# Adaptive-norm RWKV time mixing followed by a routed mixture-of-experts feed-forward

A Trainium2 kernel in raw Bass, and a series of changes to it. Each change is traced through the code, then its result is given.

The kernel cuts the 4 × 1024 tokens into 8 chunks of 512, two per batch, and gives each engine its own instruction queue with explicit semaphores. The sync engine loads and stores chunks, and GpSimd computes the inverse deviations of both norms and builds gate-scaled weights. The scalar engine normalises and evaluates exponentials, and the tensor engine transposes and multiplies into eight single-bank PSUM tensors. The vector engine runs the scans over time, the expert routing, the gate products and the residual adds. A prologue prepares modulation columns, turned weights, gates and the first chunk; the queues then run short loops over chunks in which cumulative semaphore counts, computed from the chunk number, order every hand-over.

## The inputs

The reference program's inputs, by name, type and shape:

~~~text
L0_attn_x: float32 [4, 1024, 256]
L0_attn_Wk: float32 [256, 256]
L0_attn_bk: float32 [256]
L0_attn_Wv: float32 [256, 256]
L0_attn_bv: float32 [256]
L0_attn_Wr: float32 [256, 256]
L0_attn_br: float32 [256]
L0_attn_Wo: float32 [256, 256]
L0_attn_bo: float32 [256]
L0_attn_tmk: float32 [1, 1, 256]
L0_attn_tmv: float32 [1, 1, 256]
L0_attn_tmr: float32 [1, 1, 256]
L0_attn_time_decay: float32 [256]
L0_attn_time_first: float32 [256]
L0_ffn_gate_w: float32 [8, 256]
L0_ffn_Wg: float32 [8, 256, 64]
L0_ffn_Wu: float32 [8, 256, 64]
L0_ffn_Wd: float32 [8, 64, 256]
L0_ffn_sWg: float32 [256, 128]
L0_ffn_sWu: float32 [256, 128]
L0_ffn_sWd: float32 [128, 256]
L0_c: float32 [4, 256]
L0_wmod: float32 [256, 1536]
~~~

## The kernel

This version passes the check below. Parts that the changes do not touch are left out, as marked.

~~~python
from collections import namedtuple
from contextlib import ExitStack
import concourse.bass as bass
from concourse import mybir
ALU = mybir.AluOpType
ACT = mybir.ActivationFunctionType
AX = mybir.AxisListType
F32 = mybir.dt.float32
F32R = mybir.dt.float32r
P = 128
B, T, H = 4, 1024, 256
KH = H // P
CH = 512
TT = CH // P
NC = B * T // CH
E, M = 8, 64
NP = E * M // P
NB = NP + 1
EPS = 1e-5
START = -1e30
K, V, R, O = range(4)
EXP_SET = "natural_log_exp_and_others"
SILU_SET = "silu_and_others"
Chunk = namedtuple("Chunk", "n batch half")
def chunk(n):
    return Chunk(n, n // 2, n % 2)
def chunk_in_loop(i, offset):
    return Chunk(2 * i + offset, i + offset // 2, offset % 2)
def adaln_rwkv_moe(nc, x, vectors, Wk, Wv, Wr, Wo, bo, gate_w, Wg, Wu, Wd, sWg, sWu, sWd, wmod, out):
    x_chunks = x.rearrange("b (g t p) h -> (b g) p t h", t=TT, p=P)
    out_chunks = out.rearrange("b (g t p) h -> (b g) p t h", t=TT, p=P)
    with ExitStack() as ctx:
        def sb(name, shape, dt=F32):
            return ctx.enter_context(nc.sbuf_tensor(name, shape, dt))
        def sem(name):
            return ctx.enter_context(nc.semaphore(name))
# ... lines 37 to 52 left out
        WT = sb("WT", [P, 4, KH, H])
# ... lines 54 to 94 left out
        mm = [ctx.enter_context(nc.psum_tensor(f"mm{i}", [P, CH], F32)) for i in range(4)]
        yo = [ctx.enter_context(nc.psum_tensor(f"yo{i}", [P, CH], F32)) for i in range(2)]
        tp = ctx.enter_context(nc.psum_tensor("tp", [P, CH], F32))
        cb = ctx.enter_context(nc.psum_tensor("cb", [P, CH], F32))
# ... lines 99 to 102 left out
                self.mv = sb(f"{name}_mv", [P, TT, 2])
                self.ve = sb(f"{name}_ve", [P, TT])
                self.rstd = sb(f"{name}_rstd", [P, TT])
                self.mr = sb(f"{name}_mr", [P, TT])
                self.shift = sb(f"{name}_shift", [P, TT])
                self.xn = sb(f"{name}_xn", [P, TT, H])
                self.bn_done = sem(f"{name}_bn_done")
                self.mv_done = sem(f"{name}_mv_done")
                self.pool_step = sem(f"{name}_pool_step")
                self.rstd_done = sem(f"{name}_rstd_done")
                self.xn_done = sem(f"{name}_xn_done")
                self.turned = sem(f"{name}_turned")
                self.h_done = sem(f"{name}_h_done")
        norm1, norm2 = Norm("n1"), Norm("n2")
        gabo = ga
        gate_rows = norm2.xn[0:B, 0:2, :]
        gate_size = norm2.xn[0:B, 2:4, :]
        pick_row = ev[0:B, 0, :].rearrange("p (b n) -> p b n", n=P)
        rows_in, wmod_in1, wmod_in2, sq_in, up_in, dn_in, bo_in, gw_in = (
            sem(n) for n in ("rows_in", "wmod_in1", "wmod_in2", "sq_in", "up_in", "dn_in", "bo_in", "gw_in"))
        consts_done, ident_done, sel_done = sem("consts_done"), sem("ident_done"), sem("sel_done")
        init_done = sem("init_done")
        cols_turned, cols_done, cond_done, decay_done, rest_done = (
            sem(n) for n in ("cols_turned", "cols_done", "cond_done", "decay_done", "rest_done"))
        modc_mm, modc_done, gates_mm, gates_step, gates_spread, gates_done = (
            sem(n) for n in ("modc_mm", "modc_done", "gates_mm", "gates_step", "gates_spread", "gates_done"))
        ones_step, bias_cleared, gabo_done, bias_round, bias_done = (
            sem(n) for n in ("ones_step", "bias_cleared", "gabo_done", "bias_round", "bias_done"))
        w_turned, wt_done, wog_done, gwt_done = (
            sem(n) for n in ("w_turned", "wt_done", "wog_done", "gwt_done"))
        up_hi_done, up_lo_done, wdg_done = sem("up_hi_done"), sem("up_lo_done"), sem("wdg_done")
        x_loaded = [sem(f"x_loaded{h}") for h in range(2)]
        stored = [sem(f"stored{h}") for h in range(2)]
        part_mixed = sem("part_mixed")
        mixed_done = sem("mixed_done")
        kvr_mm = sem("kvr_mm")
        kvr_done = sem("kvr_done")
        seed_done = sem("seed_done")
# ... lines 141 to 176 left out
        mod1_done, mod2_done = sem("mod1_done"), sem("mod2_done")
        ROUTE_STEPS = 19
        block = ctx.enter_context(nc.Block())
        def wait(eng, s, value):
            if not (isinstance(value, int) and value <= 0):
                eng.wait_ge(s, value)
        @block.sync
        def _(sp):
            def load(c, first=False):
                if not first:
                    wait(sp, x1_done, 2 * (c.n - 1))
                sp.dma_start(x_in[c.half][:, :, :], x_chunks[c.n]).then_inc(x_loaded[c.half], 16)
            def store(c):
                wait(sp, x2_done, 2 * (c.n + 1))
                sp.dma_start(out_chunks[c.n], x1[c.half][:, :, :]).then_inc(stored[c.half], 16)
            load(chunk(0), first=True)
            for h in range(2):
                sp.sem_inc(stored[h], 16)
            for q, loaded in ((slice(0, 2 * H), wmod_in1), (slice(2 * H, 6 * H), wmod_in2)):
                sp.dma_start(wmod_sb[:, :, q], wmod[:, q].rearrange("(k p) q -> p k q", p=P)).then_inc(loaded, 16)
            load(chunk(1), first=True)
            sp.dma_start(bo_b[:, :], bo.rearrange("(a h) -> a h", a=1).to_broadcast([P, H])
                         ).then_inc(bo_in, 16)
            for kc in range(KH):
                sp.dma_start(w_up[:, kc, 0, P:].rearrange("p (e m) -> p e m", m=M),
                             Wg[:, kc * P:(kc + 1) * P, :].rearrange("e p m -> p e m")).then_inc(up_in, 16)
                sp.dma_start(w_up[:, kc, 0, 0:P], sWg[kc * P:(kc + 1) * P, :]).then_inc(up_in, 16)
            sp.dma_start(w_dn[:, 1:, :], Wd.rearrange("(i e) m h -> (e m) i h", e=2)).then_inc(dn_in, 16)
            sp.dma_start(w_dn[:, 0, :], sWd).then_inc(dn_in, 16)
            load(chunk(2))
            with sp.Fori(0, 2) as i:
                for offset in (0, 1):
                    load(chunk_in_loop(i, offset + 3))
                    store(chunk_in_loop(i, offset))
            load(chunk(NC - 1))
            for n in range(4, NC):
                store(chunk(n))
            for h in range(2):
                sp.wait_ge(stored[h], 16 * (NC // 2 + 1))
        @block.gpsimd
        def _(pool):
            nc.gpsimd.memset(ident[:, :], 0.0).then_inc(consts_done, 1)
            nc.gpsimd.memset(sel_f[:, :, :], 0.0).then_inc(consts_done, 1)
            nc.gpsimd.memset(small[:, 0, :], EPS).then_inc(consts_done, 1)
            nc.gpsimd.memset(small[:, 1, :], -0.5).then_inc(consts_done, 1)
            nc.gpsimd.memset(small[:, 2, :], 0.0).then_inc(consts_done, 1)
            nc.gpsimd.memset(pick_row[:, :, :], 0.0).then_inc(consts_done, 1)
            pool.wait_ge(consts_done, 6)
            nc.gpsimd.affine_select(out=ident[:, :], in_=ident[:, :], compare_op=ALU.not_equal, fill=1.0,
                                    base=0, pattern=[[-1, P]], channel_multiplier=1).then_inc(ident_done, 1)
# ... lines 227 to 229 left out
            for part in range(2):
                pool.wait_ge(sel_done, part) if part else None
                nc.gpsimd.affine_select(
                    out=sel_f[:, :, :].rearrange("p i (e m) -> p i e m", m=M),
                    in_=sel_f[:, :, :].rearrange("p i (e m) -> p i e m", m=M),
                    compare_op=ALU.not_equal, fill=1.0, base=-E * part,
                    pattern=[[-2, NP], [-1, 2], [0, M]], channel_multiplier=1).then_inc(sel_done, 1)
            def rstd(norm, c):
                wait(pool, norm.mv_done, TT * (c.n + 1))
                wait(pool, norm.xn_done, TT * c.n)
                nc.gpsimd.tensor_tensor(norm.ve[:, :], norm.mv[:, :, 1], small[:, 0, :], ALU.add
                                        ).then_inc(norm.pool_step, 1)
                pool.wait_ge(norm.pool_step, 3 * c.n + 1)
                nc.gpsimd.tensor_tensor(norm.rstd[:, :], norm.ve[:, :], small[:, 1, :], ALU.pow
                                        ).then_inc(norm.pool_step, 1)
                pool.wait_ge(norm.pool_step, 3 * c.n + 2)
                nc.gpsimd.tensor_tensor(norm.mr[:, :], norm.mv[:, :, 0], norm.rstd[:, :], ALU.mult
                                        ).then_inc(norm.pool_step, 1)
                pool.wait_ge(norm.pool_step, 3 * c.n + 3)
                nc.gpsimd.tensor_tensor(norm.shift[:, :], small[:, 2, :], norm.mr[:, :], ALU.subtract
                                        ).then_inc(norm.rstd_done, 1)
            rstd(norm1, chunk(0))
            pool.wait_ge(gates_done, 2 * B)
            pool.wait_ge(wt_done, 4)
            for b in range(B):
                nc.gpsimd.tensor_tensor(WoG[:, b, :, :], WT[:, O, :, :],
                                        ga[:, b, :].unsqueeze(1).to_broadcast([P, KH, H]), ALU.mult
                                        ).then_inc(wog_done, 1)
            pool.wait_ge(bo_in, 16)
            pool.wait_ge(wog_done, B)
            nc.gpsimd.tensor_tensor(gabo[0:33, :, :], ga[0:33, :, :],
                                    bo_b[0:33, :].unsqueeze(1).to_broadcast([33, B, H]), ALU.mult
                                    ).then_inc(gabo_done, 1)
            pool.wait_ge(gabo_done, 1)
            rstd(norm1, chunk(1))
            pool.wait_ge(bias_round, 2)
            nc.gpsimd.tensor_tensor(bias_r[32:33, :, :], gabo[32:33, :, :], bias_r[32:33, :, :].bitcast(F32),
                                    ALU.subtract).then_inc(bias_done, 1)
            pool.wait_ge(bias_done, 1)
            pool.wait_ge(up_hi_done, 4)
            for kc in range(KH):
                for gu in range(2):
                    nc.gpsimd.tensor_tensor(w_up_l[:, kc, gu, :], w_up[:, kc, gu, :],
                                            w_up_h[:, kc, gu, :].bitcast(F32), ALU.subtract
                                            ).then_inc(up_lo_done, 1)
            rstd(norm2, chunk(0))
            pool.wait_ge(dn_in, 32)
            for b in range(B):
                for e in range(NB):
                    nc.gpsimd.tensor_tensor(WdG[:, b, e, :], w_dn[:, e, :], gb[:, b, :], ALU.mult
                                            ).then_inc(wdg_done, 1)
            with pool.Fori(0, 3) as i:
                for offset in (1, 2):
                    rstd(norm1, chunk_in_loop(i, offset + 1))
                    rstd(norm2, chunk_in_loop(i, offset))
            rstd(norm2, chunk(NC - 1))
        @block.scalar
        def _(ac):
            def normalise(norm, src, c, pick_mod=True):
                wait(ac, norm.rstd_done, c.n + 1)
                wait(ac, norm.turned, KH * c.n)
                for t in range(TT):
                    nc.scalar.activation(norm.xn[:, t, :], src[:, t, :], ACT.Identity,
                                         bias=norm.shift[:, t:t + 1], scale=norm.rstd[:, t:t + 1]
                                         ).then_inc(norm.xn_done, 1)
                if pick_mod:
                    pick(norm, c)
            def pick(norm, c):
                if c.half == 0:
                    mod, first, done = (mod1, 0, mod1_done) if norm is norm1 else (mod2, 2, mod2_done)
                    nc.scalar.activation(mod[:, :, :], modc[:, first:first + 2, :, bass.ds(c.batch, 1)]
                                         .rearrange("p q k b -> p q (k b)"), ACT.Identity).then_inc(done, 1)
            def affine1(c, kc):
                ac.wait_ge(norm1.turned, KH * c.n + kc + 1)
                wait(ac, mixed_done, 3 * KH * c.n)
                ac.wait_ge(mod1_done, c.batch + 1)
                scale, shift = mod1[:, 1, kc:kc + 1], mod1[:, 0, kc:kc + 1]
                last = nc.scalar.activation(hT[c.half][:, kc, 1:CH + 1], tp[:, :], ACT.Identity,
                                            bias=shift, scale=scale)
                if c.half == 0:
                    last = nc.scalar.activation(hT[1][:, kc, 0:1], tp[:, CH - 1:CH], ACT.Identity,
                                                bias=shift, scale=scale)
                last.then_inc(norm1.h_done, 1)
            def affine2(c, kc):
                src = (tp, cb)[kc]
                ac.wait_ge(mod2_done, c.batch + 1)
                ac.wait_ge(norm2.turned, KH * c.n + kc + 1)
                scale, shift = mod2[:, 1, kc:kc + 1], mod2[:, 0, kc:kc + 1]
                nc.scalar.activation(h2_h[:, kc, :], src[:, :], ACT.Identity, bias=shift, scale=scale)
                nc.scalar.activation(h2[:, kc, :], src[:, :], ACT.Identity, bias=shift, scale=scale
                                     ).then_inc(norm2.h_done, 1)
            def add_bias(c, j):
                w, kc = divmod(j, KH)
                ac.wait_ge(kvr_mm, 3 * KH * c.n + j + 1)
                nc.scalar.activation(kvr[:, w, kc, :], mm[j % 4][:, :], ACT.Identity,
                                     bias=bias_cols[w][:, kc:kc + 1]).then_inc(kvr_done, 1)
            def part_mix(c, w):
                if w == 0:
                    wait(ac, kvr_mm, 3 * KH * c.n)
                for kc in range(KH):
                    if w == 0:
                        ac.wait_ge(norm1.h_done, KH * c.n + kc + 1)
                    nc.scalar.activation(mixed[:, w, kc, :], hT[c.half][:, kc, 0:CH], ACT.Identity,
                                         scale=rest[:, KH * w + kc:KH * w + kc + 1]).then_inc(part_mixed, 1)
            def state_exponentials(c):
                for n, j in enumerate((1, 0)):
                    ac.wait_ge(arg_done, 5 * c.n + 2 + n)
                    nc.scalar.activation(arg[:, j, :, :], arg[:, j, :, :], ACT.Exp).then_inc(exp_done, 1)
            def output_exponentials(c):
                ac.wait_ge(arg_done, 5 * c.n + 5)
                for j, sign in ((2, 1.0), (3, -1.0)):
                    nc.scalar.activation(arg[:, j, :, :], tmp[:, :, :], ACT.Relu, scale=sign
                                         ).then_inc(relu_done, 1)
                for j in range(2):
                    ac.wait_ge(relu_done, 2 * c.n + j + 1)
                    nc.scalar.activation(arg[:, 2 + j, :, :], arg[:, 2 + j, :, :], ACT.Exp, scale=-1.0
                                         ).then_inc(exp_done, 1)
            def reciprocal_seed(c):
                ac.wait_ge(den_done, c.n + 1)
                nc.scalar.activation(rec, den, ACT.Ln).then_inc(ln_done, 1)
                ac.wait_ge(ln_done, c.n + 1)
                nc.scalar.activation(rec, rec, ACT.Exp, scale=-1.0).then_inc(rec_done, 1)
            def tanh_r(c):
                ac.wait_ge(kvr_done, 3 * KH * (c.n + 1))
                nc.scalar.activation(sgm, sgm, ACT.Tanh, scale=0.5).then_inc(sgm_done, 1)
            def silu(c, e):
                ac.wait_ge(up_mm, 2 * (NB * c.n + e) + 1)
                nc.scalar.activation(sg[:, e, :], mm[(6 + 2 * e) % 4][:, :], ACT.Silu).then_inc(silu_done, 1)
# ... lines 358 to 373 left out
            def gap_exponential(c):
                ac.wait_ge(gap_done, c.n + 1)
                nc.scalar.activation(r1[:, 3, :], r1[:, 2, :], ACT.Exp).then_inc(gap_exp, 1)
            def comb_out(c):
                ac.wait_ge(comb_turned, c.n + 1)
                nc.scalar.activation(combT[:, :], cb[0:2 * E, :], ACT.Identity).then_inc(combT_done, 1)
            def step(prev, cur, nxt):
# ... lines 381 to 402 left out
                else:
                    affine2(cur, 0)
                    affine2(cur, 1)
                    gap_exponential(cur)
            ac.dma_start(rows[:, :], vectors).then_inc(rows_in, 16)
            for w, src in enumerate((Wk, Wv, Wr, Wo)):
                ac.dma_start(w_nat[:, w, :, :], src.rearrange("(a p) h -> p a h", p=P)).then_inc(sq_in, 16)
            ac.dma_start(gw[:, :], gate_w).then_inc(gw_in, 16)
            for kc in range(KH):
                ac.dma_start(w_up[:, kc, 1, P:].rearrange("p (e m) -> p e m", m=M),
                             Wu[:, kc * P:(kc + 1) * P, :].rearrange("e p m -> p e m")).then_inc(up_in, 16)
                ac.dma_start(w_up[:, kc, 1, 0:P], sWu[kc * P:(kc + 1) * P, :]).then_inc(up_in, 16)
            nc.scalar.preload_act_table_set(SILU_SET)
            ac.wait_ge(cols_done, 1)
            nc.scalar.activation(condT[:, :], cols[:, 0:2 * B], ACT.Silu).then_inc(cond_done, 1)
            nc.scalar.preload_act_table_set(EXP_SET)
            nc.scalar.activation(decay[:, :], col["td"], ACT.Exp).then_inc(decay_done, 1)
# ... lines 420 to 474 left out
        def _(pe):
            def turn(norm, c, kc, dst):
                for t in range(TT):
                    last = nc.tensor.transpose(dst[:, t * P:(t + 1) * P], norm.xn[:, t, kc * P:(kc + 1) * P],
                                               ident[:, :])
                last.then_inc(norm.turned, 1)
            def turn1(c, kc, first=False):
                if kc == 0:
                    pe.wait_ge(norm1.xn_done, TT * (c.n + 1))
                    if not first:
                        pe.wait_ge(route_step, ROUTE_STEPS * (c.n - 2) + 1)
                else:
                    pe.wait_ge(norm1.h_done, KH * c.n + 1)
                turn(norm1, c, kc, tp)
            def turn2(c):
                pe.wait_ge(norm2.xn_done, TT * (c.n + 1))
                turn(norm2, c, 0, tp)
                turn(norm2, c, 1, cb)
            def project(c, parts, first=False):
                for j in parts:
                    w, oc = divmod(j, KH)
                    if oc == 0:
                        pe.wait_ge(mixed_done, 3 * KH * c.n + KH * (w + 1))
                    if j >= 4:
                        pe.wait_ge(kvr_done, 3 * KH * c.n + j - 3)
                    elif not first:
                        if j % 2 == 0:
                            pe.wait_ge(silu_done, NB * (c.n - 2) + 4 + j // 2)
                        else:
                            pe.wait_ge(prod_done, NB * (c.n - 2) + 4 + j // 2)
                    for kc in range(KH):
                        last = nc.tensor.matmul(mm[j % 4][:, :], WT[:, w, kc, oc * P:(oc + 1) * P],
                                                mixed[:, w, kc, :], start=(kc == 0), stop=(kc == KH - 1))
                    last.then_inc(kvr_mm, 1)
            def output(c, tiles):
                pe.wait_ge(rw_done, c.n + 1)
                for t in tiles:
                    dst = yo[t // 2][:, (t % 2) * H:(t % 2 + 1) * H]
                    nc.tensor.matmul(dst, ones_r[:, :], bias_r[:, c.batch, :], start=True, stop=False)
                    for kc in range(KH):
                        last = nc.tensor.matmul(dst, rw[:, kc, t * P:(t + 1) * P], WoG[:, c.batch, kc, :],
                                                start=False, stop=(kc == KH - 1))
                last.then_inc(wo_mm, 1)
            def logits(c):
                pe.wait_ge(h2lo_done, c.n + 1)
                for t in range(TT):
                    at, tok = 2 * E * t, slice(t * P, (t + 1) * P)
                    for kc in range(KH):
                        nc.tensor.matmul(tp[:, at:at + 2 * E], h2_h[:, kc, tok], gw_hl[:, kc, :],
                                         start=(kc == 0), stop=False, skip_group_check=True)
                        last = nc.tensor.matmul(tp[:, at:at + E], h2_l[:, kc, tok], gw_hl[:, kc, 0:E],
                                                start=False, stop=(kc == KH - 1), skip_group_check=True)
                last.then_inc(logits_mm, 1)
            def turn_comb(c):
                pe.wait_ge(comb_done, c.n + 1)
                for t in range(TT):
                    last = nc.tensor.transpose(cb[0:2 * E, t * P:(t + 1) * P], comb[:, t, :].bitcast(F32),
                                               ident[:, :])
                last.then_inc(comb_turned, 1)
            def up(c, i, after_up=False):
# ... lines 535 to 539 left out
                else:
                    pe.wait_ge(kvr_done, 3 * KH * (c.n + 1) + 3 + i)
                n = 0
                for w, rhs in ((w_up_h, h2_h), (w_up_h, h2_l), (w_up_l, h2_h)):
# ... lines 544 to 548 left out
            def spread_comb(c, e):
                if e == 1:
                    pe.wait_ge(combT_done, c.n + 1)
                else:
                    pe.wait_ge(act_done, NP * c.n + min(e - 1, 2))
                nc.tensor.matmul(comb_bank[e][:, :], sel[:, e - 1, :], combT[:, :], start=True, stop=True
                                 ).then_inc(comb_mm, 1)
# ... lines 556 to 569 left out
            def step(prev, cur, nxt):
# ... lines 571 to 589 left out
                if prev:
                    up(prev, 8)
                    up(prev, 9)
                    if nxt:
                        pe.wait_ge(norm1.h_done, KH * (nxt.n + 1))
                    spread_comb(prev, 4)
                if nxt:
# ... lines 597 to 606 left out
            pe.wait_ge(ident_done, 2)
            pe.wait_ge(rows_in, 16)
            nc.tensor.transpose(yo[1][:, 0:24], rows[:, :], ident[0:24, 0:24]).then_inc(cols_turned, 1)
            def turn_weights(w):
                pe.wait_ge(sq_in, 4 * 16)
                for kc in range(KH):
                    for oc in range(KH):
                        last = nc.tensor.transpose(mm[w][:, kc * H + oc * P:kc * H + (oc + 1) * P],
                                                   w_nat[:, w, oc, kc * P:(kc + 1) * P], ident[:, :])
                last.then_inc(w_turned, 1)
            def modulation(n, q):
                for oc in range(KH):
                    for kc in range(KH):
                        at = (n * KH + oc) * B
                        last = nc.tensor.matmul(
                            cb[:, at:at + B], wmod_sb[:, kc, q * H + oc * P:q * H + (oc + 1) * P],
                            condT[:, :].rearrange("p (b k) -> p k b", k=KH)[:, kc, :],
                            start=(kc == 0), stop=(kc == KH - 1))
                last.then_inc(modc_mm, 1)
            pe.wait_ge(cond_done, 1)
            pe.wait_ge(wmod_in1, 16)
            modulation(0, 0)
            modulation(1, 1)
            pe.wait_ge(norm1.xn_done, TT)
            turn(norm1, chunk(0), 0, tp)
            turn_weights(K)
            pe.wait_ge(norm1.h_done, 1)
            turn(norm1, chunk(0), 1, tp)
            for w in (V, R, O):
                turn_weights(w)
            pe.wait_ge(wmod_in2, 16)
            pe.wait_ge(modc_done, 2)
            modulation(2, 3)
            modulation(3, 4)
            for g, q in enumerate((2, 5)):
                for kc in range(KH):
                    last = nc.tensor.matmul(
                        yo[0][0:B, g * H:(g + 1) * H],
                        condT[:, :].rearrange("p (b k) -> p k b", k=KH)[:, kc, :],
                        wmod_sb[:, kc, q * H:(q + 1) * H], start=(kc == 0), stop=(kc == KH - 1))
            last.then_inc(gates_mm, 1)
            pe.wait_ge(gw_in, 16)
            pe.wait_ge(modc_done, 4)
            for kc in range(KH):
                last = nc.tensor.transpose(cb[:, kc * E:(kc + 1) * E], gw[:, kc * P:(kc + 1) * P],
                                           ident[0:E, 0:E])
            last.then_inc(w_turned, 1)
            pe.wait_ge(gates_step, 4)
            for b in range(B):
                if b >= 2:
                    pe.wait_ge(gates_done, 2 * (b - 1))
                nc.tensor.matmul(yo[b % 2][:, :], pick_row[:, b, :],
                                 gate_rows.rearrange("p g h -> p (g h)"), start=True, stop=True
                                 ).then_inc(gates_spread, 1)
            pe.wait_ge(wt_done, 4)
            pe.wait_ge(init_done, 1)
            project(chunk(0), range(6), first=True)
            turn1(chunk(1), 0, first=True)
            turn1(chunk(1), 1)
            pe.wait_ge(kvr_done, 3 * KH)
            project(chunk(1), range(2), first=True)
            pe.wait_ge(bias_done, 1)
            output(chunk(0), (0, 1))
            output(chunk(0), (2, 3))
            project(chunk(1), range(2, 4), first=True)
            turn2(chunk(0))
            project(chunk(1), range(4, 6))
            pe.wait_ge(gwt_done, 3)
            logits(chunk(0))
            pe.wait_ge(up_lo_done, 4)
            pe.wait_ge(wdg_done, B * NB)
            with pe.Fori(0, 3) as i:
                for offset in (1, 2):
                    step(*(chunk_in_loop(i, offset + d) for d in (-1, 0, 1)))
            step(chunk(NC - 2), chunk(NC - 1), None)
            last = chunk(NC - 1)
            for i in range(2 * NB):
                up(last, i, after_up=True)
                if i == 1:
                    turn_comb(last)
                if i > 2 and i % 2:
                    spread_comb(last, i // 2)
            for t in range(TT):
                down(last, t, last_chunk=True)
        @block.vector
        def _(ve):
            def stats(norm, src, c, ready):
                wait(ve, norm.rstd_done, c.n)
                wait(ve, ready[0], ready[1])
                for t in range(TT):
                    nc.vector.bn_stats(norm.stats[:, t, :], src[:, t, :]).then_inc(norm.bn_done, 1)
                ve.wait_ge(norm.bn_done, TT * (c.n + 1))
                nc.vector.memset(pace[:, :], 0.0)
                for t in range(TT):
                    nc.vector.bn_aggr(norm.mv[:, t, :], norm.stats[:, t, :]).then_inc(norm.mv_done, 1)
            def stats1(c):
                stats(norm1, x_in[c.half], c, (x_loaded[c.half], 16 * (c.batch + 1)))
            def mix(c, w):
                for kc in range(KH):
                    ve.wait_ge(part_mixed, 3 * KH * c.n + KH * w + kc + 1)
                    nc.vector.scalar_tensor_tensor(
                        out=mixed[:, w, kc, :], in0=hT[c.half][:, kc, 1:CH + 1],
                        scalar=mix_cols[w][:, kc:kc + 1], in1=mixed[:, w, kc, :],
                        op0=ALU.mult, op1=ALU.add).then_inc(mixed_done, 1)
            def scan_max(c):
                if c.half:
# ... lines 713 to 717 left out
                for h in range(KH):
                    ve.wait_ge(kvr_done, 3 * KH * c.n + h + 1)
                    nc.vector.tensor_tensor_scan(state[:, 0, h, 1:CH + 1],
                                                 decay[:, h:h + 1].to_broadcast([P, CH]),
                                                 kvr[:, K, h, :], state[:, 0, h, 0:1], ALU.add, ALU.max
                                                 ).then_inc(pp_done, 1)
                def state_arg(h):
                    ve.wait_ge(pp_done, KH * c.n + h + 1)
                    nc.vector.scalar_tensor_tensor(out=arg[:, 0, h, :], in0=state[:, 0, h, 0:CH],
                                                   scalar=decay[:, h:h + 1], in1=state[:, 0, h, 1:CH + 1],
                                                   op0=ALU.add, op1=ALU.subtract).then_inc(arg_done, 1)
                state_arg(0)
                ve.wait_ge(pp_done, KH * (c.n + 1))
                nc.vector.tensor_tensor(arg[:, 1, :, :], kvr[:, K, :, :], state[:, 0, :, 1:CH + 1],
                                        ALU.subtract).then_inc(arg_done, 1)
                state_arg(1)
                for h in range(KH):
                    nc.vector.scalar_tensor_tensor(out=tmp[:, h, :], in0=kvr[:, K, h, :],
                                                   scalar=col["tf"][:, h:h + 1], in1=state[:, 0, h, 0:CH],
                                                   op0=ALU.add, op1=ALU.subtract).then_inc(arg_done, 1)
            e1_state, e2_state, e1_out, e2_out = (arg[:, j, :, :] for j in range(4))
            v_all, aa_prev, bb_prev = kvr[:, V, :, :], state[:, 1, :, 0:CH], state[:, 2, :, 0:CH]
            def scan_bb(c):
                ve.wait_ge(kvr_done, 3 * KH * c.n + 2 * KH)
                ve.wait_ge(exp_done, 4 * c.n + 1)
                nc.vector.tensor_tensor(ev[:, :, :], e2_state, v_all, ALU.mult).then_inc(ev_done, 1)
                ve.wait_ge(exp_done, 4 * c.n + 2)
                for h in range(KH):
                    nc.vector.tensor_tensor_scan(state[:, 2, h, 1:CH + 1], arg[:, 0, h, :], arg[:, 1, h, :],
                                                 state[:, 2, h, 0:1], ALU.mult, ALU.add).then_inc(bb_done, 1)
            def scan_aa(c):
                ve.wait_ge(ev_done, c.n + 1)
                for h in range(KH):
                    nc.vector.tensor_tensor_scan(state[:, 1, h, 1:CH + 1], arg[:, 0, h, :], ev[:, h, :],
                                                 state[:, 1, h, 0:1], ALU.mult, ALU.add).then_inc(aa_done, 1)
            def out_sums(c, n):
                if n == 0:
                    ve.wait_ge(exp_done, 4 * c.n + 3)
                    ve.wait_ge(bb_done, KH * (c.n + 1))
                    nc.vector.tensor_tensor(den, e1_out, bb_prev, ALU.mult).then_inc(part_done, 1)
                elif n == 1:
                    ve.wait_ge(aa_done, KH * (c.n + 1))
                    nc.vector.tensor_tensor(num, e1_out, aa_prev, ALU.mult).then_inc(part_done, 1)
                elif n == 2:
                    ve.wait_ge(exp_done, 4 * c.n + 4)
                    ve.wait_ge(part_done, 3 * c.n + 1)
                    nc.vector.tensor_tensor(den, den, e2_out, ALU.add).then_inc(den_done, 1)
                elif n == 3:
                    nc.vector.tensor_tensor(ev[:, :, :], e2_out, v_all, ALU.mult).then_inc(part_done, 1)
                else:
                    ve.wait_ge(part_done, 3 * c.n + 3)
                    nc.vector.tensor_tensor(num, num, ev[:, :, :], ALU.add).then_inc(num_done, 1)
            def divide(c, n):
                if n == 0:
                    ve.wait_ge(rec_done, c.n + 1)
                    nc.vector.tensor_tensor(tmp[:, :, :], den, rec, ALU.mult).then_inc(newton_done, 1)
                elif n == 1:
                    ve.wait_ge(num_done, c.n + 1)
                    nc.vector.tensor_tensor(ev[:, :, :], num, rec, ALU.mult).then_inc(newton_done, 1)
                elif n == 2:
                    ve.wait_ge(newton_done, 3 * c.n + 2)
                    nc.vector.scalar_tensor_tensor(out=num, in0=tmp[:, :, :], scalar=2.0, in1=ev[:, :, :],
                                                   op0=ALU.subtract, op1=ALU.mult).then_inc(newton_done, 1)
                else:
                    ve.wait_ge(newton_done, 3 * c.n + 3)
                    ve.wait_ge(sgm_done, c.n + 1)
                    nc.vector.scalar_tensor_tensor(out=rw, in0=sgm, scalar=1.0, in1=num,
                                                   op0=ALU.add, op1=ALU.mult).then_inc(rw_done, 1)
            def residual1(c, k):
                if k == 0:
                    ve.wait_ge(stored[c.half], 16 * (c.batch + 1))
                ve.wait_ge(wo_mm, 2 * c.n + k + 1)
                nc.vector.tensor_tensor(
                    x1[c.half][:, 2 * k:2 * k + 2, :], yo[k][:, :].rearrange("p (t h) -> p t h", t=2),
                    x_in[c.half][:, 2 * k:2 * k + 2, :], ALU.add).then_inc(x1_done, 1)
            def residual2(c, k):
                ve.wait_ge(down_mm, 2 * c.n + k + 1)
                nc.vector.tensor_tensor(
                    x1[c.half][:, 2 * k:2 * k + 2, :], yo[k][:, :].rearrange("p (t h) -> p t h", t=2),
                    x1[c.half][:, 2 * k:2 * k + 2, :], ALU.add).then_inc(x2_done, 1)
            def low_part(c):
                ve.wait_ge(norm2.h_done, KH * (c.n + 1))
                nc.vector.tensor_tensor(h2_l[:, :, :], h2, h2_h[:, :, :].bitcast(F32), ALU.subtract
                                        ).then_inc(h2lo_done, 1)
            def route(c, n):
# ... lines 803 to 805 left out
                V = nc.vector
# ... lines 807 to 827 left out
                elif n == 8:
                    V.tensor_tensor(gap, v2, v1, ALU.subtract).then_inc(gap_done, 1)
                    ins = V.tensor_tensor(eq, l2, wide(v2), ALU.is_equal)
                elif n == 9:
# ... lines 832 to 856 left out
            def route_all(c):
                for n in range(ROUTE_STEPS + 1):
                    route(c, n)
            def gate_up(c, e):
                ve.wait_ge(silu_done, NB * c.n + e + 1)
                ve.wait_ge(up_mm, 2 * (NB * c.n + e) + 2)
                dst = sg if e else act
                nc.vector.tensor_tensor(dst[:, e, :], mm[(7 + 2 * e) % 4][:, :], sg[:, e, :], ALU.mult
                                        ).then_inc(prod_done, 1)
            def weigh(c, e):
                ve.wait_ge(comb_mm, NP * c.n + e)
                ve.wait_ge(prod_done, NB * c.n + e + 1)
                nc.vector.tensor_tensor(act[:, e, :], comb_bank[e][:, :], sg[:, e, :], ALU.mult).then_inc(act_done, 1)
            def step(prev, cur, nxt):
                if prev:
# ... lines 872 to 914 left out
                    route_all(cur)
                residual2(prev, 1)
            for e in range(E):
                nc.vector.memset(prio[:, :, e], float(E - e))
            nc.vector.memset(hT[0][:, :, 0:1], 0.0)
            nc.vector.memset(bias_r[:, :, :].bitcast(F32), 0.0).then_inc(bias_cleared, 1)
            nc.vector.memset(norm2.xn[:, 3, 0:P], 1.0).then_inc(ones_step, 1)
            ve.wait_ge(ones_step, 1)
            nc.vector.tensor_copy(ones_r[:, :], norm2.xn[:, 3, 0:P]).then_inc(ones_step, 1)
            ve.wait_ge(sel_done, 2)
            nc.vector.tensor_copy(sel[:, :, :], sel_f[:, :, :]).then_inc(init_done, 1)
            ve.wait_ge(cols_turned, 1)
            nc.vector.tensor_copy(cols[:, :], yo[1][:, 0:24]).then_inc(cols_done, 1)
            ve.wait_ge(cols_done, 1)
            nc.vector.tensor_scalar(rest[:, :], cols[:, 2 * B:2 * B + 3 * KH], -1.0, 1.0, ALU.mult, ALU.add
                                    ).then_inc(rest_done, 1)
            stats1(chunk(0))
            def modulation_out(n):
                ve.wait_ge(modc_mm, n // 2 * 2 + 2)
                nc.vector.tensor_scalar(modc[:, n, :, :],
                                        cb[:, n * KH * B:(n + 1) * KH * B].rearrange("p (k b) -> p k b", b=B),
                                        float(n % 2), None, ALU.add).then_inc(modc_done, 1)
            modulation_out(0)
            modulation_out(1)
            ve.wait_ge(decay_done, 1)
            nc.vector.tensor_scalar(decay[:, :], decay[:, :], -1.0, None, ALU.mult).then_inc(decay_done, 1)
            for w in range(4):
                ve.wait_ge(w_turned, w + 1)
                nc.vector.tensor_scalar(WT[:, w, :, :], mm[w][:, :].rearrange("p (k h) -> p k h", k=KH),
                                        -0.5 if w == O else 1.0, None, ALU.mult).then_inc(wt_done, 1)
            modulation_out(2)
            modulation_out(3)
            raw = yo[0][0:B, :].rearrange("p (g h) -> p g h", g=2)
            ve.wait_ge(gates_mm, 1)
            ve.wait_ge(ones_step, 2)
            nc.vector.tensor_scalar(gate_rows, raw, 0.0, 2.0, ALU.is_ge, ALU.mult).then_inc(gates_step, 1)
            ve.wait_ge(gates_step, 1)
            nc.vector.scalar_tensor_tensor(out=gate_size, in0=gate_rows, scalar=1.0, in1=raw,
                                           op0=ALU.subtract, op1=ALU.mult).then_inc(gates_step, 1)
            ve.wait_ge(gates_step, 2)
            nc.vector.tensor_scalar(gate_size, gate_size, 0.25, None, ALU.max).then_inc(gates_step, 1)
            ve.wait_ge(gates_step, 3)
            nc.vector.scalar_tensor_tensor(out=gate_rows, in0=gate_rows, scalar=1.0, in1=gate_size,
                                           op0=ALU.subtract, op1=ALU.mult).then_inc(gates_step, 1)
            for w in range(3):
                mix(chunk(0), w)
# ... lines 961 to 972 left out
            nc.vector.tensor_tensor(gw_hl[:, :, E:2 * E], gwT[:, :, :], gw_hl[:, :, 0:E].bitcast(F32),
                                    ALU.subtract).then_inc(gwt_done, 1)
            residual1(chunk(0), 0)
            residual1(chunk(0), 1)
# ... lines 977 to 999 left out
_INS = ['L0_attn_Wk', 'L0_attn_Wv', 'L0_attn_Wr', 'L0_attn_Wo', 'L0_attn_bo', 'L0_ffn_gate_w', 'L0_ffn_Wg',
        'L0_ffn_Wu', 'L0_ffn_Wd', 'L0_ffn_sWg', 'L0_ffn_sWu', 'L0_ffn_sWd', 'L0_wmod']
_ROWS = ['L0_c', 'L0_attn_tmk', 'L0_attn_tmv', 'L0_attn_tmr', 'L0_attn_bk', 'L0_attn_bv', 'L0_attn_br',
         'L0_attn_time_decay', 'L0_attn_time_first']
def kernel(**inputs):
# ... lines 1005 to 1013 left out
    for name, value in given.items():
        a = _np.ascontiguousarray(value)
        arrays[f"in_{name}_dram"] = a
        args.append(nc.dram_tensor(f"in_{name}_dram", a.shape, _mybir.dt.from_np(a.dtype), kind="ExternalInput").ap())
    out = nc.dram_tensor("out_0_dram", (B, T, H), F32, kind="ExternalOutput").ap()
# ... lines 1019 to 1022 left out
~~~

## The check

Each version is built for the chip and then run in the instruction-level simulator with its race detector on. The run must end, and the outputs must be finite and agree with the reference within bounds. A version can fail by a data race (a PSUM bank conflict among them), a semaphore race, a deadlock, NaN or inf, wrong values, a read of memory that it has not written, or a refusal by the build. The simulator fills memory that was never written with NaN and refuses most reads of bytes that still belong to an earlier tile.

## Change 1, to the kernel above

~~~diff
--- before.py
+++ after.py
@@ -260,7 +260,6 @@
             nc.gpsimd.tensor_tensor(gabo[0:33, :, :], ga[0:33, :, :],
                                     bo_b[0:33, :].unsqueeze(1).to_broadcast([33, B, H]), ALU.mult
                                     ).then_inc(gabo_done, 1)
-            pool.wait_ge(gabo_done, 1)
             rstd(norm1, chunk(1))
             pool.wait_ge(bias_round, 2)
             nc.gpsimd.tensor_tensor(bias_r[32:33, :, :], gabo[32:33, :, :], bias_r[32:33, :, :].bitcast(F32),
~~~

The change removes the GpSimd queue's own wait on `gabo_done` between the in-place multiply that writes `gabo` and the call `rstd(norm1, chunk(1))`. Two things are to be checked: whether the later subtraction from `gabo[32:33, :, :]` is still ordered after that multiply through `bias_round`, and whether every other reader of `gabo` is held by a wait of its own on `gabo_done`.

The multiply writes `gabo[0:33, :, :]`. The next Pool instruction is the first of `rstd(norm1, chunk(1))`, an add that raises `norm1.pool_step` from 3 to 4, and the queue then stops at `pool.wait_ge(norm.pool_step, 3 * c.n + 1)`, which is 4. The Trainium skill's GPSIMD page says that a core starts an instruction once it has finished its share of the one before, and that completion needs all eight cores. Count 4 therefore shows that cores 0 to 2 have finished the multiply. The subtraction stands behind that wait, and behind `bias_round` at 2 as well.

For other readers, the multiply keeps `.then_inc(gabo_done, 1)`, so a wait on that count means what it meant. Every later Pool increment, from that add's on, still follows the multiply.

Only the add may now overlap the multiply. It reads `norm1.mv` and `small` and writes `norm1.ve`, which the multiply does not touch. Both start at partition 0, so each core keeps to its own 16 partitions.

Verdict: it passes the check.

Result: the version passed the check.

## Change 2, on top of change 1

~~~diff
--- before.py
+++ after.py
@@ -118,8 +118,8 @@
         gate_rows = norm2.xn[0:B, 0:2, :]
         gate_size = norm2.xn[0:B, 2:4, :]
         pick_row = ev[0:B, 0, :].rearrange("p (b n) -> p b n", n=P)
-        rows_in, wmod_in1, wmod_in2, sq_in, up_in, dn_in, bo_in, gw_in = (
-            sem(n) for n in ("rows_in", "wmod_in1", "wmod_in2", "sq_in", "up_in", "dn_in", "bo_in", "gw_in"))
+        rows_in, cond_in, sq_in, up_in, dn_in, bo_in, gw_in = (
+            sem(n) for n in ("rows_in", "cond_in", "sq_in", "up_in", "dn_in", "bo_in", "gw_in"))
         consts_done, ident_done, sel_done = sem("consts_done"), sem("ident_done"), sem("sel_done")
         init_done = sem("init_done")
         cols_turned, cols_done, cond_done, decay_done, rest_done = (
@@ -192,8 +192,8 @@
             load(chunk(0), first=True)
             for h in range(2):
                 sp.sem_inc(stored[h], 16)
-            for q, loaded in ((slice(0, 2 * H), wmod_in1), (slice(2 * H, 6 * H), wmod_in2)):
-                sp.dma_start(wmod_sb[:, :, q], wmod[:, q].rearrange("(k p) q -> p k q", p=P)).then_inc(loaded, 16)
+            for q in (slice(0, 2 * H), slice(2 * H, 6 * H)):
+                sp.dma_start(wmod_sb[:, :, q], wmod[:, q].rearrange("(k p) q -> p k q", p=P)).then_inc(cond_in, 16)
             load(chunk(1), first=True)
             sp.dma_start(bo_b[:, :], bo.rearrange("(a h) -> a h", a=1).to_broadcast([P, H])
                          ).then_inc(bo_in, 16)
@@ -264,7 +264,6 @@
             pool.wait_ge(bias_round, 2)
             nc.gpsimd.tensor_tensor(bias_r[32:33, :, :], gabo[32:33, :, :], bias_r[32:33, :, :].bitcast(F32),
                                     ALU.subtract).then_inc(bias_done, 1)
-            pool.wait_ge(bias_done, 1)
             pool.wait_ge(up_hi_done, 4)
             for kc in range(KH):
                 for gu in range(2):
@@ -623,7 +622,7 @@
                             start=(kc == 0), stop=(kc == KH - 1))
                 last.then_inc(modc_mm, 1)
             pe.wait_ge(cond_done, 1)
-            pe.wait_ge(wmod_in1, 16)
+            pe.wait_ge(cond_in, 16)
             modulation(0, 0)
             modulation(1, 1)
             pe.wait_ge(norm1.xn_done, TT)
@@ -633,8 +632,7 @@
             turn(norm1, chunk(0), 1, tp)
             for w in (V, R, O):
                 turn_weights(w)
-            pe.wait_ge(wmod_in2, 16)
-            pe.wait_ge(modc_done, 2)
+            pe.wait_ge(cond_in, 2 * 16)
             modulation(2, 3)
             modulation(3, 4)
             for g, q in enumerate((2, 5)):
@@ -929,7 +927,7 @@
                                     ).then_inc(rest_done, 1)
             stats1(chunk(0))
             def modulation_out(n):
-                ve.wait_ge(modc_mm, n // 2 * 2 + 2)
+                ve.wait_ge(modc_mm, n + 1)
                 nc.vector.tensor_scalar(modc[:, n, :, :],
                                         cb[:, n * KH * B:(n + 1) * KH * B].rearrange("p (k b) -> p k b", b=B),
                                         float(n % 2), None, ALU.add).then_inc(modc_done, 1)
~~~

The change counts both `wmod_sb` loads on one semaphore, `cond_in`, drops GpSimd's wait on `bias_done` and the tensor engine's wait for two `modc_done`, and lets `modulation_out(n)` start at `n + 1`. Two things are to be checked: whether `cond_in` at 16 means columns `0:2 * H` have landed, and whether `modulation_out` never reads bank `cb` while `modulation` writes it.

The sync engine issues the two `wmod_sb` loads with no wait between them, and each carries `.then_inc(cond_in, 16)`. With 128 partitions each load is split over 16 DMA engines, and each engine adds 1 when its own share has landed. The Trainium skill's DMA page warns that two transfers in flight on one semaphore fill each other's count. Let nine engines have landed their share of columns `0:2 * H`, and seven of those also their share of the second load. `cond_in` is 9 + 7 = 16 and `pe.wait_ge(cond_in, 16)` passes, while `modulation(0, 0)` and `modulation(1, 1)` read columns 0 to 511 with seven shares missing.

`modulation_out(0)` now passes at `modc_mm` 1, raised by `modulation(0, 0)`. The tensor engine goes straight on to `modulation(1, 1)`, which writes columns 8 to 15 of `cb` while the vector engine may read columns 0 to 7. `cb` is one 2 KiB bank, so this can collide and is a second fault. The wait on `cond_in` stands ahead of every write to `cb` by `modulation`, so it is met first.

Verdict: it fails with a semaphore race.

Result: the version failed with a semaphore race.

~~~text
SemaphoreRace: PE (I-839) waits for semaphore $115 cond_in >= 16, which can be met by SP (I-55) (incremented it to 16) and also by SP (I-56) (incremented it to 32): on hardware the wait may pass after either.
~~~

## Change 3, to the kernel above

~~~diff
--- before.py
+++ after.py
@@ -118,8 +118,8 @@
         gate_rows = norm2.xn[0:B, 0:2, :]
         gate_size = norm2.xn[0:B, 2:4, :]
         pick_row = ev[0:B, 0, :].rearrange("p (b n) -> p b n", n=P)
-        rows_in, wmod_in1, wmod_in2, sq_in, up_in, dn_in, bo_in, gw_in = (
-            sem(n) for n in ("rows_in", "wmod_in1", "wmod_in2", "sq_in", "up_in", "dn_in", "bo_in", "gw_in"))
+        rows_in, cond_in, sq_in, up_in, dn_in, bo_in, gw_in = (
+            sem(n) for n in ("rows_in", "cond_in", "sq_in", "up_in", "dn_in", "bo_in", "gw_in"))
         consts_done, ident_done, sel_done = sem("consts_done"), sem("ident_done"), sem("sel_done")
         init_done = sem("init_done")
         cols_turned, cols_done, cond_done, decay_done, rest_done = (
@@ -192,8 +192,8 @@
             load(chunk(0), first=True)
             for h in range(2):
                 sp.sem_inc(stored[h], 16)
-            for q, loaded in ((slice(0, 2 * H), wmod_in1), (slice(2 * H, 6 * H), wmod_in2)):
-                sp.dma_start(wmod_sb[:, :, q], wmod[:, q].rearrange("(k p) q -> p k q", p=P)).then_inc(loaded, 16)
+            for q in (slice(0, 2 * H), slice(2 * H, 6 * H)):
+                sp.dma_start(wmod_sb[:, :, q], wmod[:, q].rearrange("(k p) q -> p k q", p=P)).then_inc(cond_in, 16)
             load(chunk(1), first=True)
             sp.dma_start(bo_b[:, :], bo.rearrange("(a h) -> a h", a=1).to_broadcast([P, H])
                          ).then_inc(bo_in, 16)
@@ -265,7 +265,6 @@
             pool.wait_ge(bias_round, 2)
             nc.gpsimd.tensor_tensor(bias_r[32:33, :, :], gabo[32:33, :, :], bias_r[32:33, :, :].bitcast(F32),
                                     ALU.subtract).then_inc(bias_done, 1)
-            pool.wait_ge(bias_done, 1)
             pool.wait_ge(up_hi_done, 4)
             for kc in range(KH):
                 for gu in range(2):
@@ -624,7 +623,7 @@
                             start=(kc == 0), stop=(kc == KH - 1))
                 last.then_inc(modc_mm, 1)
             pe.wait_ge(cond_done, 1)
-            pe.wait_ge(wmod_in1, 16)
+            pe.wait_ge(cond_in, 16)
             modulation(0, 0)
             modulation(1, 1)
             pe.wait_ge(norm1.xn_done, TT)
@@ -634,8 +633,7 @@
             turn(norm1, chunk(0), 1, tp)
             for w in (V, R, O):
                 turn_weights(w)
-            pe.wait_ge(wmod_in2, 16)
-            pe.wait_ge(modc_done, 2)
+            pe.wait_ge(cond_in, 2 * 16)
             modulation(2, 3)
             modulation(3, 4)
             for g, q in enumerate((2, 5)):
@@ -930,7 +928,7 @@
                                     ).then_inc(rest_done, 1)
             stats1(chunk(0))
             def modulation_out(n):
-                ve.wait_ge(modc_mm, n // 2 * 2 + 2)
+                ve.wait_ge(modc_mm, n + 1)
                 nc.vector.tensor_scalar(modc[:, n, :, :],
                                         cb[:, n * KH * B:(n + 1) * KH * B].rearrange("p (k b) -> p k b", b=B),
                                         float(n % 2), None, ALU.add).then_inc(modc_done, 1)
~~~

The change merges `wmod_in1` and `wmod_in2` into `cond_in`, removes the waits on `bias_done` in the GpSimd queue and on two `modc_done` in the tensor queue, and makes `modulation_out(n)` wait for `n + 1`. Two things are to be checked: whether `modulation` and `modulation_out` never access bank `cb` at once, and whether 16 counts of `cond_in` can come only from the first `wmod_sb` load.

`modulation(0, 0)` writes columns 0 to 7 of `cb` and raises `modc_mm` to 1; `modulation(1, 1)` follows on the tensor queue with no wait and writes columns 8 to 15. `ve.wait_ge(modc_mm, n + 1)` lets `modulation_out(0)` read columns 0 to 7 at count 1, during those writes. `cb` holds 512 fp32 values per partition, one 2 KiB bank, and the Trainium skill's PSUM page counts a tensor write beside a vector read of one bank and quadrant as a collision even at disjoint columns. This place does not hold.

The tensor queue meets the other place first, since `pe.wait_ge(cond_in, 16)` precedes `modulation(0, 0)`. Both `wmod_sb` loads add 16 to `cond_in`, and the sync queue starts the second without waiting for the first. Each load's 16 counts come singly from 16 engines that finish independently. Twelve counts from the first load and four from the second also make 16. The wait then passes with four engines' shares of columns `0:2 * H` still absent, and the matmuls read `wmod_sb` bytes that have not landed.

Verdict: it fails with a semaphore race.

Result: the version failed with a semaphore race.

~~~text
SemaphoreRace: PE (I-840) waits for semaphore $115 cond_in >= 16, which can be met by SP (I-55) (incremented it to 16) and also by SP (I-56) (incremented it to 32): on hardware the wait may pass after either.
~~~
